# A change to a kernel

A Trainium2 kernel in raw Bass. Each change is traced through the code before it is run; then its result is given, and at the end why.

## The inputs

The reference program's inputs, by name, type and shape:

~~~text
x: float32 [4, 512, 128]
ctx_1024: float32 [4, 77, 128]
itok_BxS_0_1023: int32 [4, 512]
itok_BxS2_0_2047: int32 [4, 77]
mask_Bx1xSxS2_if1: int32 [4, 1, 512, 77]
L0_xattn_W_out: float32 [128, 128]
L0_xattn_b_out: float32 [128]
L0_ffn_W1: float32 [8, 128, 512]
L0_ffn_b1: float32 [8, 512]
L0_ffn_W2: float32 [8, 512, 128]
L0_ffn_b2: float32 [8, 128]
L0_ffn_Wr: float32 [128, 8]
L0_ffn_br: float32 [8]
L1_xattn_W_q: float32 [128, 128]
L1_xattn_b_q: float32 [128]
L1_xattn_W_k: float32 [128, 128]
L1_xattn_b_k: float32 [128]
L1_xattn_W_v: float32 [128, 128]
L1_xattn_b_v: float32 [128]
L1_ffn_router_w: float32 [128, 8]
L1_ffn_router_b: float32 [8]
L1_ffn_sw1: float32 [128, 256]
L1_ffn_sb1: float32 [256]
L1_ffn_sw2: float32 [256, 128]
L1_ffn_sb2: float32 [128]
L1_ffn_rw1: float32 [8, 128, 256]
L1_ffn_rb1: float32 [8, 256]
L1_ffn_rw2: float32 [8, 256, 128]
L1_ffn_rb2: float32 [8, 128]
L2_xattn_q1_w: float32 [128, 128]
L2_xattn_q2_w: float32 [128, 128]
L2_xattn_kv1_w: float32 [256, 128]
L2_xattn_kv2_w: float32 [256, 128]
L2_xattn_proj_w: float32 [128, 128]
L2_xattn_proj_b: float32 [128]
L2_xattn_norm_w: float32 [128]
L2_xattn_lambda_1: float32 [1, 16, 1, 1]
L2_xattn_lambda_2: float32 [1, 16, 1, 1]
L2_ffn_Wg: float32 [128, 8]
L2_ffn_bg: float32 [8]
L2_ffn_W1: float32 [8, 128, 512]
L2_ffn_b1: float32 [8, 512]
L2_ffn_W2: float32 [8, 512, 128]
L2_ffn_b2: float32 [8, 128]
L3_xattn_Wqkv: float32 [384, 128]
L3_xattn_Wout: float32 [128, 128]
L3_xattn_b_out: float32 [128]
L3_xattn_Wgate: float32 [128, 128]
L3_xattn_b_gate: float32 [128]
L3_xattn_gamma: float32 [128]
L3_xattn_beta: float32 [128]
L3_ffn_rms_weight: float32 [128]
L3_ffn_gate_w: float32 [8, 128]
L3_ffn_w1: float32 [8, 448, 128]
L3_ffn_w2: float32 [8, 128, 448]
L3_ffn_w3: float32 [8, 448, 128]
~~~

## The kernel

This version passes the check below. Parts that the changes do not touch are left out, as marked.

~~~python
from contextlib import ExitStack
import numpy as np
import concourse.bass as bass
from concourse import mybir
F32 = mybir.dt.float32
F32R = mybir.dt.float32r
I32 = mybir.dt.int32
U32 = mybir.dt.uint32
ALU = mybir.AluOpType
ACT = mybir.ActivationFunctionType
AX = mybir.AxisListType
P = 128
B, S, K, D = 4, 512, 77, 128
# ... lines 14 to 16 left out
H, HD = 16, D // 16
RG, HR = 4, 4
# ... lines 19 to 28 left out
BLOCKS = [(g, FIRST_HALF[g], 0) for g in range(4)] + [(g, SECOND_HALF[g], 1) for g in range(4)]
# ... lines 30 to 73 left out
def build(nc, x_in, par_in, mask_in, w_in, out, sorted_rows_of, sorted_y):
# ... lines 75 to 77 left out
    def under(name, widths, skip=()):
        with ExitStack() as freed:
            tensors = []
            for i, n in enumerate(widths):
# ... lines 82 to 93 left out
        def at(self, n):
            return self.base + n
    def sem(name, total=1):
        return Signal(name, total)
    with ctx:
# ... lines 99 to 112 left out
        q_stack_2, key_stack_1 = under("stack_a", [4 * 512, HR * RG * K], skip=[2 * NT * ROW])
        key_pieces_a = under("key_pieces_a", [HR * K, HR * K], skip=[2 * NT * ROW + 4 * 512 + RG * HR * K])
# ... lines 115 to 121 left out
        q_stack_1, key_stack_0 = under("stack_b", [4 * 512, RG * HR * K], skip=[6 * B * HR * K])
        key_piece_b = under("key_piece_b", [HR * K], skip=[2 * B * HR * K + 4 * 512])[0]
        key_piece_c = under("key_piece_c", [HR * K], skip=[6 * B * HR * K + 4 * 512 + RG * HR * K])[0]
# ... lines 125 to 127 left out
        regB = sb("regB", [P, 11264])
# ... lines 129 to 132 left out
        vwide = sb("vwide", [P, 3, B, RG, 32])
# ... lines 134 to 157 left out
        max_rows = score_flat[:, 0:4 * P].rearrange("p (j g c) -> p j g c", j=TG, g=RG)
# ... lines 159 to 232 left out
        def sync_program(sp, last_x_done, x_dones, sparse_sync):
            for g in range(NG):
                if g == 1:
                    sp.dma_start(par[:, 0:NPAR_FIRST], par_in[:, 0:NPAR_FIRST]).then_inc(par_in_1, 16)
                sp.dma_start(X[:, TG * g:TG * g + TG, :], x_in[:, TG * g:TG * g + TG, :]).then_inc(x_loaded[g], 16)
            sp.dma_start(qb[:, 0:NT * K].bitcast(I32), mask_in).then_inc(mask_loaded, 16)
            sp.dma_start(par[:, NPAR_FIRST:NPAR], par_in[:, NPAR_FIRST:NPAR]).then_inc(par_in_2, 16)
            for f in ("L0f", "L1f"):
                if f == "L1f":
                    sp.wait_ge(const_ready, 1)
                    for s in ("L2f", "L3f"):
                        for e in range(E + 1):
                            r0, r1 = e * REGION, min((e + 1) * REGION, SORTED)
                            sp.dma_start(sorted_rows_of[s][r0:r1, :].rearrange("(n p) c -> p n c", p=P),
                                         empty_row[:, :].unsqueeze(1).to_broadcast([P, (r1 - r0) // P, ROW])).then_inc(emptied[s], 16)
                    sp.wait_ge(x_dones[0].sem, x_dones[0].at(NT))
                w1, w3, w2 = views(f)
                rows = FFNS[f]["rows"]
                for i in range(3):
                    e0, e1 = third(f, i)
                    sp.dma_start(w1[:, e0:e1, :], w_in[f][0][:, e0:e1, :]).then_inc(w_loaded[f][i], 16)
                    sp.dma_start(w2[0:rows, e0:e1, :, :], w_in[f][1][:, e0:e1, :, :]).then_inc(w_loaded[f][i], 16)
            for tiles_sync in sparse_sync:
                tiles_sync(sp)
            for g in range(NG):
                sp.wait_ge(last_x_done.sem, last_x_done.at(TG * (g + 1)))
                sp.dma_start(out[:, TG * g:TG * g + TG, :], X[:, TG * g:TG * g + TG, :]).then_inc(stored, 16)
            sp.wait_ge(stored, 16 * NG)
        kv_first = {}
        def kv_stage(tag):
# ... lines 263 to 285 left out
            def tensor_keys(pe):
                if first_k:
                    pe.wait_ge(kv_read.sem, kv_read.at(first_k))
                for i, w in enumerate(keysW):
# ... lines 290 to 341 left out
            def vector_keys(v, st):
                for i, w in enumerate(keysW):
# ... lines 344 to 384 left out
            def vector_blocks(v, st, which):
                for i in which:
                    n, j0, j1 = first_vb + i, VB * i, min(VB * i + VB, NBLK)
                    v.wait_ge(kv_psum.sem, kv_psum.at(in_psum - total + n + 1))
                    if wide:
                        w = WIDE[i]
                        nc.vector.tensor_tensor(vwide[0:w, i, :, :, :], PS[0:w, bank(n), :].rearrange("p (b g c) -> p b g c", b=B, g=RG),
                                                pc("head_cols", w)[:, 32 * i:32 * i + 32].unsqueeze(1).unsqueeze(1).to_broadcast([w, B, RG, 32]),
# ... lines 393 to 428 left out
            def vector_low(v, g):
                cols = slice(g * 512, g * 512 + 512)
                v.wait_ge(kv_first["upper"].sem, kv_first["upper"].at(g + 1))
                nc.vector.tensor_tensor(x_low[:, cols], xnT[:, cols], x_up[:, cols].bitcast(F32), ALU.subtract)\
                    .then_inc(kv_first["q_ready"].sem, 1)
# ... lines 434 to 437 left out
        def norm_stage(tag, x_ready, twice=False, post=None, before=None):
# ... lines 439 to 454 left out
            def vector_functions(v, st):
                def statistics(g):
                    c = slice(TG * g, TG * g + TG)
# ... lines 458 to 511 left out
            def pool_group(p, g):
                c = slice(TG * g, TG * g + TG)
# ... lines 514 to 537 left out
            def transpose_group(pe, g, at=None):
# ... lines 539 to 544 left out
                if g >= 2 and at is None:
                    read = upper_ready or xT_ready
                    pe.wait_ge(read.sem, read.at(g - 1))
# ... lines 548 to 560 left out
            def scalar_group(a, g, at=None):
                a.wait_ge(xT_psum.sem, xT_psum.at(g + 1))
                cols = slice(g * 512, g * 512 + 512)
# ... lines 564 to 577 left out
        def proj_stage(tag, xT_ready, ff):
# ... lines 579 to 584 left out
            q_ready = sem("q_ready", NG if tag == "L3x" else 0)
            def bank(i):
                return {"L1x": (2, 3, 6, 7)[i % 4], "L2x": (0, 2, 6, 6)[i // 2 % 4] + i % 2, "L3x": 4 + i % 2}[tag]
            def tensor_group(pe, g):
                pe.wait_ge(xT_ready.sem, xT_ready.at(g + 1))
                for s in range(n):
                    i = n * g + s
                    if i == 0 and tag != "L3x":
                        read, n_read = ff["hidden_read"]
                        pe.wait_ge(read.sem, read.at(n_read))
# ... lines 595 to 610 left out
            if tag == "L2x":
# ... lines 612 to 616 left out
                def vector_group(v, g):
                    for s in range(2):
                        c = slice(g * 512, g * 512 + 512)
# ... lines 620 to 628 left out
            def scalar_upper(a, g):
                c = slice(g * 512, g * 512 + 512)
                a.wait_ge(q_sum.sem, q_sum.at(g + 1))
                nc.scalar.activation(x_up[:, c], qb[:, c], ACT.Copy).then_inc(q_up.sem, 1)
            def lower(v, g):
                c = slice(g * 512, g * 512 + 512)
                v.wait_ge(q_up.sem, q_up.at(g + 1))
                nc.vector.tensor_tensor(x_low[:, c], qb[:, c], x_up[:, c].bitcast(F32), ALU.subtract)\
                    .then_inc(q_ready.sem, 1)
            def rotate(v, g, banks):
                c = slice(g * 512, g * 512 + 512)
# ... lines 640 to 645 left out
            return dict(tensor_group=tensor_group, project=project, scalar_upper=scalar_upper, lower=lower, rotate=rotate,
                        used=q_used, ready=q_ready, per=1)
        def key_stage(tag, sets, kv):
            kb = kb_of[tag]
            key_halves = halves_of[tag][:, 0:2 * sets * B * K].rearrange("p (s u n) -> p s u n", s=sets, u=2)
            kb_ready = sem("kb_ready", 4 * sets)
# ... lines 652 to 656 left out
            def pool_key_halves(p, st):
                if tag == "L0x":
                    p.wait_ge(par_in_1, 16)
                else:
                    keys, n_keys = kv["kT_ready"]
                    p.wait_ge(keys.sem, keys.at(n_keys))
                for s in range(sets):
                    src, (up, low) = kv["keysT"][s], (key_halves[:, s, i, :] for i in range(2))
                    if tag == "L3x":
                        nc.gpsimd.tensor_scalar(low, src, float(HD) ** -0.5, None, ALU.mult).then_inc(p_step, st.one())
                        p.wait_ge(p_step, st.n)
                        src = low
                    nc.gpsimd.tensor_scalar(up.bitcast(F32R), src, 1.0, None, ALU.mult).then_inc(p_step, st.one())
                    p.wait_ge(p_step, st.n)
                    nc.gpsimd.tensor_tensor(low, src, up, ALU.subtract).then_inc(p_step, st.one())
                p.wait_ge(p_step, st.n)
            def pool_spread(p, part):
                for s in range(sets):
# ... lines 675 to 681 left out
        def wide_stage(tag, q_ready, kv, nm, lead, frees, route):
            sets = 2
            passes = B * sets
            steps = 3 * passes
            scale = float(HD) ** -0.5
            kb = kb_of[tag]
            ky = key_stage(tag, sets, kv)
            kb_ready = ky["ready"]
            q = [(x_up, x_low), (q2_up, q2_low)]
            def q_stack(i):
                return q_stacks[i % 3][:, :].rearrange("p (r n) -> p r n", r=RG)
            def key_stack(i, r):
                if i % 3 == 2:
                    return key_stack_2[r][:, :]
                return key_stacks[i % 3][:, r * HR * K:(r + 1) * HR * K]
            stack_rows = [sem(f"stack_rows{n}", 16 * 24 * len(range(n, passes, 3))) for n in range(3)]
            stack_ones = [sem(f"stack_ones{n}", 16 * RG) for n in range(3)]
            stack_shift = sem("stack_shift", 16 * RG * passes)
            max_psum = sem("maxima_psum", 8 * passes)
            max_read = sem("maxima_read", 8 * passes)
            rows_ready = sem("maxima_split", passes)
            turn_psum = sem("maxima_turned", passes)
            shift_ready = sem("shift", passes)
            prod_ready = sem("products", 2 * steps)
            exp_ready = sem("wide_exp", 2 * steps)
            sums_psum = sem("wide_sums", steps)
            rec_ready = sem("wide_reciprocal", passes)
            sums_used = sem("wide_sums_used", passes)
            att_ready = sem("attended", B)
            sq_ready = sem("squares", B)
            ss_psum = sem("square_sums", B)
            ss_read = sem("square_sums_read", B)
            rms_ready = sem("rms", B)
            y_psum = sem("wide_y", B)
            x_done = sem("x_done", NT)
            cleared = sem("maxima_rows_cleared", 1)
            constants = sem("wide_constants", 1)
            biased = sem("x_biased", NG)
            def pairs(i, ps):
                return [("max", 8 * i + p) for p in ps] if i < passes else []
            def finished(i):
                return i // 2 - 1 if i >= 2 and i % 2 == 0 else None
            def extras(n):
                i, k = divmod(n, 3)
                b = finished(i)
                parts = [[], [], [], []]
                if k == 0:
                    parts[0] += pairs(i + 1, (3,))
                    parts[1] += pairs(i + 1, (4,))
                    parts[3] += pairs(i + 1, (5,))
                if k == 1:
                    parts[0] += pairs(i + 1, (6,))
                    parts[1] += pairs(i + 1, (7,))
                    if i + 1 < passes:
                        parts[3].append(("turn", i + 1))
                    if b is not None:
                        parts[3].append(("ss", b))
                if k == 2:
                    parts[0] += pairs(i + 2, (0,))
                    parts[1] += pairs(i + 2, (1,))
                    if b is not None:
                        parts[2].append(("y", b))
                    parts[3] += pairs(i + 2, (2,))
                for kind in ("rows", "logits", "ranks"):
                    if route["due"](kind, n) is not None:
                        parts[2].append((kind, route["due"](kind, n)))
                return parts
            def of_step(n):
                parts = extras(n)
                own = [[("prod", 2 * n + h)] if n < steps else [] for h in range(2)]
                return own[0] + parts[0] + own[1] + parts[1] + parts[2] + parts[3]
            head = [("max", p) for p in range(8)] + [("turn", 0)] + [("max", 8 + p) for p in range(3)]
            uses = head + [use for n in range(steps + 3) for use in of_step(n)]
            freed = {"prod": (exp_ready, 1), "max": (max_read, 1), "turn": (shift_ready, 1), "ss": (ss_read, 1), "y": (x_done, TG),
                     "rows": (route["rows_read"], 1), "logits": (route["logits_read"], 1), "ranks": (route["ranks_read"], 1)}
            def bank_of(use):
                return 2 * (uses.index(use) % 3)
            def wait_for_banks(pe, use):
                at = uses.index(use)
                if at >= 3:
                    kind, n = uses[at - 3]
                    free, each = freed[kind]
# ... lines 764 to 769 stand in the diff
                    sp.wait_ge(kb_ready.sem, kb_ready.at(2 * sets if b == 0 else 4 * sets))
                    if i >= 3:
                        sp.wait_ge(prod_ready.sem, prod_ready.at(6 * (i - 2)))
                    for m, u_k in enumerate((0, 0, 1)):
                        for r in range(RG):
# ... lines 775 to 789 stand in the diff
                def shift_rows(i):
                    sp.wait_ge(shift_ready.sem, shift_ready.at(i + 1))
                    for r in range(RG):
# ... lines 793 to 810 stand in the diff
                    i, p = divmod(u, 8)
                    j, h = divmod(p, 2)
                    pe.wait_ge(*loaded_rows(i))
                    for r in (2 * h, 2 * h + 1):
                        last = nc.tensor.matmul(PS[:, bank_of(("max", u)) + r % 2, 0:HR * K], q_stack(i)[0:96, r, j * P:j * P + P],
                                                key_stack(i, r)[0:96, :], start=True, stop=True)
                    last.then_inc(max_psum.sem, 1)
                def turn(i):
                    pe.wait_ge(rows_ready.sem, rows_ready.at(i + 1))
                    for j in range(TG):
                        last = nc.tensor.transpose(PS[:, bank_of(("turn", i)), j * P:j * P + P], max_rows[:, j, :, :].rearrange("p g c -> p (g c)"), ident)
                    last.then_inc(turn_psum.sem, 1)
                def products(n, h):
                    i, k = divmod(n, 3)
                    w, at = WIDE[k], WIDE_AT[k]
                    if k == 0 and h == 0:
                        pe.wait_ge(stack_shift.sem, stack_shift.at(16 * RG * (i + 1)))
                        pe.wait_ge(stack_ones[i % 3].sem, stack_ones[i % 3].at(16 * RG))
                    for r in (2 * h, 2 * h + 1):
                        last = nc.tensor.matmul(PS[0:w, bank_of(("prod", 2 * n + h)) + r % 2, :], key_stack(i, r)[0:96 + 2 * HR, at:at + w],
                                                q_stack(i)[0:96 + 2 * HR, r, :], start=True, stop=True)
                    last.then_inc(prod_ready.sem, 1)
                def values(n):
                    i, k = divmod(n, 3)
                    if k == 0 and i:
                        pe.wait_ge(sums_used.sem, sums_used.at(i))
                    pe.wait_ge(exp_ready.sem, exp_ready.at(2 * (n + 1)))
                    w = WIDE[k]
                    for r in range(RG):
                        nc.tensor.matmul(PS[32 * r:32 * r + 32, 6, :], vwide[0:w, k, i // sets, r, :], hT[0:w, n % 2, r, :],
                                         start=k == 0, stop=k == 2)
                def sums(n):
                    k = n % 3
                    w = WIDE[k]
                    for r in range(RG):
                        last = nc.tensor.matmul(PS[32 * r:32 * r + 32, 7, :], pc("head_cols", w)[:, 32 * k:32 * k + 32], hT[0:w, n % 2, r, :],
                                                start=k == 0, stop=k == 2)
                    last.then_inc(sums_psum.sem, 1)
                def square_sums(b):
                    pe.wait_ge(sq_ready.sem, sq_ready.at(b + 1))
                    for j in range(TG):
                        last = nc.tensor.matmul(PS[:, bank_of(("ss", b)), j:j + 1], w_sq[:, j * P:j * P + P], pc("ones")[:, 0:1], start=True, stop=True)
                    last.then_inc(ss_psum.sem, 1)
                def project(b):
                    pe.wait_ge(att_ready.sem, att_ready.at(b + 1))
                    pe.wait_ge(constants.sem, constants.at(1))
                    for j in range(TG):
                        last = nc.tensor.matmul(PS[:, bank_of(("y", b)), j * P:j * P + P], w_att[:, j * P:j * P + P], pc("L2x_wo"), start=True, stop=True)
                    last.then_inc(y_psum.sem, 1)
                def do(use):
                    kind, n = use
                    wait_for_banks(pe, use)
                    if kind == "max":
                        maxima(n)
                    elif kind == "prod":
                        products(*divmod(n, 2))
                    elif kind == "turn":
                        turn(n)
                    elif kind == "ss":
                        square_sums(n)
                    elif kind == "y":
                        project(n)
                    elif kind == "rows":
                        route["tensor_rows"](pe, n, bank_of(use))
                    elif kind == "logits":
                        route["tensor_logits"](pe, n, bank_of(use))
                    else:
                        route["tensor_ranks"](pe, n, bank_of(use))
                read, n_read = kv["all_read"]
                pe.wait_ge(read.sem, read.at(n_read))
                for read, n_read in frees:
                    pe.wait_ge(read.sem, read.at(n_read))
                lead["transpose_group"](pe, 3)
                lead["project"](pe, 2)
                for use in head:
                    if use == ("max", 0):
                        pe.wait_ge(q_ready.sem, q_ready.at(2 * sets))
                    if use == ("turn", 0):
                        lead["project"](pe, 3)
                    do(use)
# ... lines 891 to 905 left out
            def vector(v, st):
                def maxima(u):
                    i, p = divmod(u, 8)
                    if i >= passes:
                        return
                    j, h = divmod(p, 2)
# ... lines 912 to 923 left out
                    m = maxima_of.rearrange("p j (g h) -> p j g h", g=RG)
                    up = max_rows[:, :, :, 0:HR]
                    nc.vector.tensor_copy(up.bitcast(F32R), m).then_inc(v_step, st.one())
                    v.wait_ge(v_step, st.n)
                    nc.vector.tensor_tensor(max_rows[:, :, :, HR:2 * HR], m, up, ALU.subtract).then_inc(rows_ready.sem, 1)
                def divide(i):
                    s = i % sets
                    v.wait_ge(rec_ready.sem, rec_ready.at(i + 1))
                    quotient = (w_first, w_second)[s]
                    nc.vector.tensor_tensor(w_check, PS[:, 7, :], w_rec, ALU.mult).then_inc(v_step, st.one())
                    if s == 0:
                        ins = nc.vector.tensor_tensor(quotient, PS[:, 6, :], w_rec, ALU.mult)
                    else:
                        ins = nc.vector.scalar_tensor_tensor(quotient, PS[:, 6, :], lam[:, 0:1], w_rec, ALU.mult, ALU.mult)
                    ins.then_inc(sums_used.sem, 1)
                    v.wait_ge(v_step, st.n)
                def correct(i):
                    b, s = divmod(i, sets)
                    quotient = (w_first, w_second)[s]
                    v.wait_ge(sums_used.sem, sums_used.at(i + 1))
                    nc.vector.scalar_tensor_tensor(quotient, w_check, 2.0, quotient, ALU.subtract, ALU.mult).then_inc(v_step, st.one())
                    if s == 0:
                        return
                    v.wait_ge(v_step, st.n)
                    if b:
                        v.wait_ge(y_psum.sem, y_psum.at(b))
                        v.wait_ge(ss_psum.sem, ss_psum.at(b))
                    nc.vector.tensor_tensor(w_att, w_second, w_first, ALU.subtract).then_inc(att_ready.sem, 1)
                    v.wait_ge(att_ready.sem, att_ready.at(b + 1))
                    nc.vector.tensor_tensor(w_sq, w_att, w_att, ALU.mult).then_inc(sq_ready.sem, 1)
                def mean_squares(b):
                    v.wait_ge(ss_psum.sem, ss_psum.at(b + 1))
                    if b:
                        v.wait_ge(rms_ready.sem, rms_ready.at(b))
                    nc.vector.tensor_scalar(oss[:, :], PS[:, bank_of(("ss", b)), 0:TG], 1.0 / D, RMS_EPS, ALU.mult, ALU.add).then_inc(ss_read.sem, 1)
                def finish(b):
                    v.wait_ge(biased.sem, biased.at(b + 1))
                    v.wait_ge(rms_ready.sem, rms_ready.at(b + 1))
                    v.wait_ge(y_psum.sem, y_psum.at(b + 1))
                    for j in range(TG):
                        t = TG * b + j
                        nc.vector.scalar_tensor_tensor(X[:, t, :], PS[:, bank_of(("y", b)), j * P:j * P + P], osr[:, j:j + 1], X[:, t, :], ALU.mult, ALU.add)\
                            .then_inc(x_done.sem, 1)
                lead["lower"](v, 1)
                for p in range(11):
                    maxima(p)
                    if p in (3, 7):
                        lead["lower"](v, p // 4 + 2)
                for n in range(steps + 3):
                    i, k = divmod(n, 3)
                    b = finished(i)
                    route["vector_step_first"](v, st, n, bank_of)
                    if k == 0:
                        for p in (3, 4, 5):
                            maxima(8 * (i + 1) + p)
                    if k == 1:
                        maxima(8 * (i + 1) + 6)
                        maxima(8 * (i + 1) + 7)
                        if i:
                            divide(i - 1)
                            correct(i - 1)
                        if b is not None:
                            mean_squares(b)
                    if k == 2:
                        maxima(8 * (i + 2))
                        maxima(8 * (i + 2) + 1)
                        if b is not None:
                            finish(b)
                        maxima(8 * (i + 2) + 2)
                    route["vector_step"](v, st, n)
            def scalar(a, st):
                def exps(n, h):
                    w = WIDE[n % 3]
                    a.wait_ge(prod_ready.sem, prod_ready.at(2 * n + h + 1))
                    if n >= 2:
                        a.wait_ge(sums_psum.sem, sums_psum.at(n - 1))
                    bank = bank_of(("prod", 2 * n + h))
                    nc.scalar.activation(hT[0:w, n % 2, 2 * h:2 * h + 2, :], PS[0:w, bank:bank + 2, :], ACT.Exp, scale=scale).then_inc(exp_ready.sem, 1)
                def shift(i):
                    a.wait_ge(turn_psum.sem, turn_psum.at(i + 1))
                    if i:
                        a.wait_ge(stack_shift.sem, stack_shift.at(16 * RG * i))
                    nc.scalar.activation(shiftT[:, :], PS[:, bank_of(("turn", i)), :], ACT.Copy).then_inc(shift_ready.sem, 1)
                def reciprocal(i):
                    a.wait_ge(sums_psum.sem, sums_psum.at(3 * (i + 1)))
                    if i:
                        a.wait_ge(sums_used.sem, sums_used.at(i))
                    nc.scalar.activation(w_ln, PS[:, 7, :], ACT.Ln).then_inc(a_step, st.one())
# ... lines 1012 to 1017 stand in the diff
                    if n < steps:
                        if n % 3 == 2 and n // 3 + 1 < passes:
# ... lines 1020 to 1025 stand in the diff
                        route["scalar_rows"](a, route["due"]("rows", n), bank_of(("rows", route["due"]("rows", n))))
            def pool_early(p, st):
                p.wait_ge(par_in_2, 16)
                ky["whole"](p, st)
                nc.gpsimd.memset(max_rows, 0.0).then_inc(cleared.sem, 1)
                nc.gpsimd.tensor_copy(minus_head[:, :], pc("minus_head")).then_inc(p_step, st.one())
                nc.gpsimd.tensor_scalar(pc("L2x_wo"), pc("L2x_wo"), pc("L2x_norm"), None, ALU.mult).then_inc(p_step, st.one())
                p.wait_ge(p_step, st.n)
                p.sem_inc(constants.sem, 1)
            def pool(p, st):
                def power(b):
                    p.wait_ge(ss_read.sem, ss_read.at(b + 1))
                    if b:
                        p.wait_ge(x_done.sem, x_done.at(TG * b))
                    nc.gpsimd.tensor_tensor(osr[:, :], oss[:, :], mhalf[:, 0:TG], ALU.pow).then_inc(rms_ready.sem, 1)
                for g in range(NG):
                    xs = X[:, TG * g:TG * g + TG, :]
                    p.wait_ge(nm["xn_ready"].sem, nm["xn_ready"].at(TG * (g + 1)))
                    nc.gpsimd.tensor_tensor(xs, xs, pc("L2x_bias").unsqueeze(1).to_broadcast([P, TG, D]), ALU.add).then_inc(biased.sem, 1)
                for b in range(B):
                    power(b)
                    if b < B - 1:
                        route["pool_power"](p, b)
                    if b == B - 2:
                        route["pool_scatter"](p, 0, range(4 * TG))
            return dict(tensor=tensor, vector=vector, scalar=scalar, pool=pool, pool_early=pool_early, sync=sync, x_done=x_done)
        def attention_stage(tag, q_ready, q_per, kv, after_nm, route=None, plain_ready=None, own=None):
            kb = kb_of[tag]
            sets = 1
            units = NT
            scale = {"L0x": float(D) ** -0.5, "L3x": 1.0}[tag]
            ky = key_stage(tag, sets, kv)
            kb_ready = ky["ready"]
            scores_ready = sem("scores", units)
            scores_used = sem("scores_used", units)
            to_shift = sem("to_shift", units)
            shifted = sem("shifted", units)
            exp_ready = sem("exp", units)
            pT_psum = sem("pT_psum", 3 * units)
            pT_ready = sem("pT", 3 * units)
            o_psum = sem("o_psum", units)
            sums_ready = sem("sums", units)
            o_back = sem("o_back", units)
            o_used = sem("o_used", units)
            o_ready = sem("o", NT)
            oT_psum = sem("oT_psum", NT)
            oT_ready = sem("oT", NT)
            y_psum = sem("y_psum", NT)
            x_done = sem("x_done", NT)
            if tag == "L3x":
                g_tanh = sem("gate_tanh", NT)
                diff_ready = sem("attended_less_xn", NT)
                residual = sem("residual", NT)
            groups = [range(i, min(i + 4, NBLK)) for i in range(0, NBLK, 4)]
            def tile_of(u):
                return u // sets
            lag = 2
            iterations = units + lag + (2 if tag == "L3x" else 1)
            next_group_at, next_logits_at, next_lower_at = ({8: 0, 12: 1}, {9: 0, 13: 1}, {12: 0, 15: 1}) if tag == "L0x" else ({}, {}, {})
            uses = []
            for u in range(iterations):
                g = route["logits_group"](u) if route else None
                if u < units:
                    uses += [("exps", 3 * u), ("exps", 3 * u + 1)]
                if g is not None:
                    uses.append(("rows", g))
                if 0 < u <= units:
                    uses.append(("back", u - 1))
                if u < units:
                    uses.append(("exps", 3 * u + 2))
                if g is not None:
                    uses.append(("logits", g))
                if route and route["ranks_part"](u) is not None:
                    uses.append(("ranks", route["ranks_part"](u)))
                if own and u in own["group_at"]:
                    uses.append(("own", own["group_at"][u]))
                if own and u in own["project_at"]:
                    uses += [("q", 2 * own["project_at"][u]), ("q", 2 * own["project_at"][u] + 1)]
                if u in next_group_at:
                    uses.append(("next", next_group_at[u]))
            turn_of = {use: i for i, use in enumerate(uses)}
            def bank_of(use):
                return 4 + turn_of[use] % 2
            def wait_for_bank(pe, use):
# ... lines 1110 to 1113 left out
                free = {"exps": pT_ready, "rows": route and route["rows_read"], "logits": route and route["logits_read"],
                        "ranks": route and route["ranks_read"], "back": o_used, "own": own and own["read"], "q": own and own["q_used"],
# ... lines 1116 to 1119 left out
            def after_unit(u):
                d = u - (sets - 1) - lag
                return d // sets if d >= 0 and d % sets == 0 and d // sets < NT else None
            def tensor(pe):
                def scores(u):
                    t, s = tile_of(u), u % sets
                    b = t // TG
                    pe.wait_ge(q_ready.sem, q_ready.at(q_per * (b + 1)))
                    pe.wait_ge(kb_ready.sem, kb_ready.at(2 * sets if b == 0 else 4 * sets))
                    if u:
                        pe.wait_ge(scores_used.sem, scores_used.at(u))
                    c = slice(t * P, t * P + P)
                    for i, (half, u_k) in enumerate(((x_up, 0), (x_up, 1), (x_low, 0))):
                        for r in range(RG):
                            dims = slice(r * P // RG, (r + 1) * P // RG)
                            last = nc.tensor.matmul(PS[:, r, 0:HR * K], half[dims, c], kb[dims, s, u_k, b, :, :],
# ... lines 1136 to 1147 left out
                def weighted(u):
                    b = tile_of(u) // TG
                    for j, (g, _, half) in enumerate(BLOCKS):
                        if j % 4 == 0:
                            pe.wait_ge(pT_ready.sem, pT_ready.at(3 * u + j // 4 + 1))
                        slot, c = slice(32 * (g % 4), 32 * (g % 4) + 32), g // 4 * P
                        last = nc.tensor.matmul(PS[slot, 6, c:c + P], vblk[0:BW, b, j, :],
                                                hT[0:BW, u % 2, j // 4, (j % 4) * P:(j % 4) * P + P],
                                                start=half == 0, stop=half == 1 or g == NTRIO - 1)
# ... lines 1157 to 1176 left out
                read, n_read = kv["all_read"]
                pe.wait_ge(read.sem, read.at(n_read))
# ... lines 1179 to 1230 left out
            def vector(v, st):
                def maxima(u, between=None):
                    t = tile_of(u)
                    v.wait_ge(scores_ready.sem, scores_ready.at(u + 1))
                    ps = PS[:, 0:RG, 0:HR * K].rearrange("p r (h k) -> p r h k", h=HR)
                    dst = score[:, u % 3, :, :]
                    dst4 = dst.rearrange("p (r h) k -> p r h k", r=RG)
# ... lines 1238 to 1242 left out
                    nc.vector.tensor_tensor(dst4, ps, other.unsqueeze(1).unsqueeze(1).to_broadcast([P, RG, HR, K]), op)\
# ... lines 1244 to 1248 left out
                def normalise(u):
                    t, s = tile_of(u), u % sets
# ... lines 1251 to 1358 left out
            def pool(p, st):
# ... lines 1360 to 1364 left out
                for t in range(NT):
# ... lines 1366 to 1373 left out
                    g, left = divmod(t - 7, TG)
# ... lines 1375 to 1383 left out
        def single_stage(tag, q_ready, kv, after_nm, nm, pj):
# ... lines 1385 to 1391 left out
            def tensor(pe):
                def scores(b):
                    pe.wait_ge(q_ready.sem, q_ready.at(b + 1))
# ... lines 1395 to 1401 left out
                read, n_read = kv["all_read"]
                pe.wait_ge(read.sem, read.at(n_read))
# ... lines 1404 to 1517 left out
                        nc.tensor.matmul(PS[:, 7, i * P:i * P + P], pc("before"), oh, start=True, stop=True)
# ... lines 1519 to 1684 left out
        def sparse_route(tag, x_ready):
# ... lines 1686 to 1690 left out
            step_of = {
                "L2f": dict(statistics=(8, 14, 20, 26), apply=(9, 15, 21), rows=(10, 16, 22), logits=(11, 17, 23), read=(12, 18, 24),
                            choose=(18, 24), second=(19, 25), ranks=(20, 26), place=(21,)),
                "L3f": dict(statistics=(6, 10, 14, 18), apply=(7, 11, 15), logits=(8, 12, 16), read=(9, 13, 17),
# ... lines 1695 to 1744 left out
                nc.tensor.matmul(place, pc("before"), onehots[:, :, t0:t1, :], start=True, stop=False)
# ... lines 1746 to 1750 left out
                    nc.tensor.matmul(within, pc("before"), onehots[:, :, t0:t1, :], start=True, stop=False)
                    last = nc.tensor.matmul(within, pc("ones"), earlier_sum[:, :, t0:t1, :], start=False, stop=True)
                last.then_inc(ranks_psum.sem, 1)
            def scalar_rows(a, g, bank):
# ... lines 1755 to 1757 left out
                c = slice(t0, t1)
                nc.scalar.activation(xnT[:, t0 * P:t1 * P], PS[:, bank, 0:(t1 - t0) * P], ACT.Copy, scale=scale).then_inc(rows_read.sem, 1)
                nc.scalar.activation(rows[:, 1, c, 0:D], rows[:, 0, c, 0:D], ACT.Copy).then_inc(second_ready.sem, 1)
            def statistics(v, st, g):
                t0, t1 = groups[g]
                c = slice(t0, t1)
# ... lines 1764 to 1872 left out
            def vector_step_first(v, st, n, bank_of):
                if due("place", n) is not None:
                    place(v, st, due("place", n), bank_of(("ranks", due("place", n))))
                if due("read", n) is not None:
                    read_logits(v, st, due("read", n), bank_of(("logits", due("read", n))))
# ... lines 1878 to 1892 left out
            def vector_start(v, st, u, bank_of):
                if due("read", u) is not None:
                    read_logits(v, st, due("read", u), bank_of(("logits", due("read", u))))
# ... lines 1896 to 1901 left out
            def pool_power(p, g):
                c = slice(*groups[g])
# ... lines 1904 to 1919 left out
            def pool_tile(p, st, t):
                g, left = divmod(t - 8, TG)
# ... lines 1922 to 2013 left out
        def sparse_stage(tag, ro, kv=None, after_nm=None, keys=None):
# ... lines 2015 to 2058 left out
            def sync(sp):
                SPE = mybir.EngineType.SP
                def load_pack(i):
                    if i >= 4:
                        sp.wait_ge(y_ready.sem, y_ready.at(i - 3))
                    sp.dma_start(pack_slots[:, i % 4, :], w_in[tag][0][:, bass.ds(experts[i], 1), :].rearrange("p o c -> p (o c)"))\
                        .then_inc(pack_loaded[i % 4].sem, 16)
                def load_rows(i):
                    if i >= 8:
                        sp.wait_ge(y_scattered[i % 4].sem, y_scattered[i % 4].at(32 * (i // 4 - 1)))
                    sp.dma_start(x_slots[:, i % 8, :, :], sorted_x[bass.ds(starts[i], SLOTS), :].rearrange("(j p) c -> p j c", p=P))\
                        .then_inc(x_slot_loaded[i % 8].sem, 16)
                experts, starts = {}, {}
                def load_places(i0, i1):
                    for kind, where, most in ((0, experts, E - 1), (1, starts, SORTED - SLOTS)):
                        got = values(tile_at[0:1, kind, i0:i1], SPE, most, sp, ro["tiles_ready"])
                        where.update(zip(range(i0, i1), got))
# ... lines 2076 to 2079 left out
                sp.wait_ge(ro["scattered"].sem, ro["scattered"].at(16 * 2 * NT))
# ... lines 2081 to 2094 left out
                for i in range(4):
                    sp.wait_ge(y_scattered[i].sem, y_scattered[i].at(32 * per_pack[i]))
                for g in range(NG):
                    sp.dma_start(y_back[:, 0, TG * g:TG * g + TG, :], y_rows(0, g)).then_inc(y_back_loaded[g].sem, 16)
            def tensor(pe):
# ... lines 2100 to 2106 left out
                def hidden(i):
# ... lines 2108 to 2110 left out
                    up, low = (xT_slots[:, i % 2, u, :] for u in range(2))
                    for k in range(chunks):
# ... lines 2113 to 2115 left out
                        for m in range(mats):
                            w_up, w_low_half = (halves[:, i % 2, m, u, k * rows:(k + 1) * rows] for u in range(2))
                            dst = PS[0:rows, 3 * m + h_banks[n % n_banks], 0:SLOTS]
                            nc.tensor.matmul(dst, w_up, up, start=True, stop=False)
                            nc.tensor.matmul(dst, w_up, low, start=False, stop=False)
                            last = nc.tensor.matmul(dst, w_low_half, up, start=False, stop=True)
# ... lines 2122 to 2142 left out
            def scalar(a, st):
# ... lines 2144 to 2150 left out
                def upper_weights(i):
# ... lines 2152 to 2154 left out
                    for m, w in enumerate(firsts(i)):
# ... lines 2156 to 2198 left out
            def vector(v, st):
                def lower(i):
                    v.wait_ge(xT_up.sem, xT_up.at(i + 1))
                    up, low = xT_slots[:, i % 2, 0, :].bitcast(F32), xT_slots[:, i % 2, 1, :]
                    if gated:
                        nc.vector.scalar_tensor_tensor(low, PS[:, x_bank, 0:SLOTS], pc("L3f_rms"), up, ALU.mult, ALU.subtract)\
                            .then_inc(xT_low.sem, 1)
                    else:
                        nc.vector.tensor_tensor(low, PS[:, x_bank, 0:SLOTS], up, ALU.subtract).then_inc(xT_low.sem, 1)
# ... lines 2208 to 2250 left out
            def combine(v, st, g):
                c = slice(TG * g, TG * g + TG)
# ... lines 2253 to 2259 left out
            def pool(p, st):
# ... lines 2261 to 2267 left out
                for i in range(TILES):
# ... lines 2269 to 2277 left out
                    if i == 15 and kv:
                        keys["halves"](p, st)
                    if i in (17, 19) and kv:
                        keys["spread"](p, (i - 17) // 2)
# ... lines 2282 to 2284 left out
        def ffn_stage(tag, nm, ro, kv=None, after_nm=None):
# ... lines 2286 to 2302 left out
            y_psum = sem("y_psum", steps)
# ... lines 2304 to 2307 left out
            def hidden_of(pe, n, ks=range(chunks)):
# ... lines 2309 to 2313 left out
                cols = slice(g * 512, g * 512 + 512)
# ... lines 2315 to 2454 left out
            def split_weights(p, st, e):
# ... lines 2456 to 2459 left out
                for m, w in enumerate(ws):
                    nc.gpsimd.tensor_copy(halves[:, e % 2, m, 0, :], w[:, e, :]).then_inc(p_step, st.one())
                p.wait_ge(p_step, st.n)
                for m, w in enumerate(ws):
# ... lines 2464 to 2469 left out
            def lower(p, g):
                p.wait_ge(upper_ready.sem, upper_ready.at(g + 1))
                p.wait_ge(logits_read.sem, logits_read.at(g + 1))
                cols = slice(g * 512, g * 512 + 512)
# ... lines 2474 to 2494 left out
        def bound_vector(v, st, b):
            v.wait_ge(mask_loaded, 16)
            tiles = slice(TG * b, TG * b + TG)
# ... lines 2498 to 2511 left out
        def after(sm, base=0):
# ... lines 2513 to 2521 left out
        for layer in range(4):
            tag = f"L{layer}x"
            next_norm = {}
            if layer == 0:
                kv = kv_stage(tag)
                nm = norm_stage(tag, x_ready)
                kv_first.update(upper=nm["upper_ready"], q_ready=sem("x_lower", NG))
# ... lines 2529 to 2541 left out
                own = dict(start=None, group_at={3: 2, 5: 3}, project_at={}, scalar_at={}, power_at={2: 2, 4: 3}, vector=own_vector,
                           read=nm["upper_ready"], q_used=None, banks_free=(nm["upper_ready"], 2),
                           transpose_group=nm["transpose_group"], scalar_group=nm["scalar_group"], pool_group=nm["pool_group"])
                at = attention_stage(tag, kv_first["q_ready"], 1, kv, next_norm, own=own)
# ... lines 2546 to 2570 left out
            else:
# ... lines 2572 to 2575 left out
                if layer == 2:
                    add(dict(pool=lambda p, st, k=keys: k["early"](p, st)))
                own = lead = None
                if layer == 3:
# ... lines 2580 to 2597 left out
                    own = dict(start=own_start, group_at={2: 2, 6: 3}, project_at={3: 2, 7: 3}, scalar_at={4: 2, 8: 3}, power_at={1: 2, 4: 3}, vector=own_vector,
                               read=nm["ready"], q_used=pj["used"], banks_free=(pj["used"], 4), pool_plain=nm["pool_plain"],
# ... lines 2600 to 2655 left out
                if layer >= 2:
                    route_x = {}
                    route = sparse_route(f"L{layer}f", lambda v, t, r=route_x: r["ready"](v, t))
                    if layer == 2:
                        at = add(wide_stage(tag, pj["ready"], kv, nm, lead, [ff["hidden_read"], ff["sums_read"]], route))
                        sparse_syncs.append(at["sync"])
                        keys.update(early=at["pool_early"])
                    else:
                        at = add(attention_stage(tag, pj["ready"], pj["per"], kv, next_norm, route, nm["plain_ready"], own))
                        keys.update(whole=at["pool_keys"], halves=at["pool_key_halves"], spread=at["pool_spread"])
# ... lines 2666 to 2673 left out
            keys = {}
# ... lines 2675 to 2688 left out
            else:
                ff = sparse_stage(tag, route, kv, norm_after_ffn, keys)
# ... lines 2691 to 2696 left out
        def _(sp):
            sync_program(sp, ff["x_done"], x_dones, sparse_syncs)
# ... lines 2699 to 2725 left out
    at = (np.arange(n_out, dtype=np.float64) + 0.5) * inv - 0.5
# ... lines 2727 to 2732 left out
def tables():
# ... lines 2734 to 2738 left out
    half = HD // 2
# ... lines 2740 to 2742 left out
    cos = np.cos(ang)[:, d % half].T
    sin = np.sin(ang)[:, d % half].T * np.where(d < half, -1.0, 1.0)[:, None]
    heads = np.arange(P)[:, None] // HD == np.arange(H)[None, :]
    def mask_of(j):
        g, first, half = BLOCKS[j]
        own = first + np.arange(BW)
        own = np.where(own // (TRIO * K) == g, own, -1)
        if half:
# ... lines 2751 to 2756 left out
    before = np.arange(P)[:, None] < np.arange(P)[None, :]
# ... lines 2758 to 2760 left out
    for i, (at, w) in enumerate(zip(WIDE_AT, WIDE)):
        head_cols[0:w, i] = head_of[at:at + w, None] == np.arange(32)[None, :] // HD
    return dict(minus_head=minus_head, head_cols=head_cols.reshape(P, -1), ident=np.eye(P), heads=heads.reshape(P, RG, HR).sum(axis=1), headsc=heads * float(HD) ** -0.5, hmask=hmask, wrap=wrap, before=before, ones=np.ones((P, P)), cos=cos, sin=sin, tbias=tb,
# ... lines 2764 to 2769 left out
def kernel(**inp):
# ... lines 2771 to 2805 left out
    for name, (at, n) in COLUMN.items():
# ... lines 2807 to 2815 left out
        at = 0
# ... lines 2817 to 2835 left out
    for f, ws in w.items():
        for i, m in enumerate(ws):
# ... lines 2838 to 2848 left out
~~~

## The check

Each version is built for the chip and then run in the instruction-level simulator with its race detector on. The run must end, and the outputs must be finite and agree with the reference within bounds. A version can fail by a data race, a semaphore race, a deadlock, NaN or inf, wrong values, a read of memory that it has not written, or a refusal by the build. The simulator fills memory that was never written with NaN and refuses most reads of bytes that still belong to an earlier tile. The race detector takes semaphore waits and drains, with what follows from them, as order. Queue order serves between TensorE's matmuls and transposes, except in the row-tile case below; on another engine it does not order a compute instruction's write after an earlier compute instruction's read, whatever the distance. It also counts as data races, when nothing orders them, two engines on one PSUM bank and 32-partition quadrant, reads included; two matmuls from different row tiles of one tiling mode into one bank and quadrant; and two Pool instructions in which different Q7 cores both read or both write the same 16 partitions, the cores being counted from each operand's start partition. A wait on an engine's compute instruction covers its earlier compute instructions. Most reads of SBUF or PSUM bytes last written under another tensor's name are refused, padding included.

## Change 1, to the kernel above

~~~diff
--- before.py
+++ after.py
@@ -764,6 +764,17 @@
                     pe.wait_ge(free.sem, free.at(each * (n + 1)))
             def loaded_rows(i):
                 return stack_rows[i % 3].sem, stack_rows[i % 3].at(16 * 24 * (i // 3 + 1))
+            def queries(a, i):
+                b, s = divmod(i, sets)
+                up, low = q[s]
+                if i >= 3:
+                    a.wait_ge(prod_ready.sem, prod_ready.at(6 * (i - 2)))
+                a.wait_ge(q_ready.sem, q_ready.at(sets * b + s + 1))
+                for m, half in enumerate((up, low, up)):
+                    for r in range(RG):
+                        dims, at = slice(32 * r, 32 * r + 32), slice(32 * m, 32 * m + 32)
+                        nc.scalar.dma_start(q_stack(i)[at, r, :].bitcast(F32), half[dims, 512 * b:512 * b + 512].bitcast(F32))\
+                            .then_inc(stack_rows[i % 3].sem, 16)
             def sync(sp):
                 def keys(i):
                     b, s = divmod(i, sets)
@@ -775,15 +786,6 @@
                             dims, at = slice(32 * r, 32 * r + 32), slice(32 * m, 32 * m + 32)
                             sp.dma_start(key_stack(i, r)[at, :].bitcast(F32), kb[dims, s, u_k, b, :, :].rearrange("p h k -> p (h k)").bitcast(F32))\
                                 .then_inc(stack_rows[i % 3].sem, 16)
-                def queries(i):
-                    b, s = divmod(i, sets)
-                    up, low = q[s]
-                    sp.wait_ge(q_ready.sem, q_ready.at(sets * b + s + 1))
-                    for m, half in enumerate((up, low, up)):
-                        for r in range(RG):
-                            dims, at = slice(32 * r, 32 * r + 32), slice(32 * m, 32 * m + 32)
-                            sp.dma_start(q_stack(i)[at, r, :].bitcast(F32), half[dims, 512 * b:512 * b + 512].bitcast(F32))\
-                                .then_inc(stack_rows[i % 3].sem, 16)
                 def ones(n):
                     for r in range(RG):
                         sp.dma_start(key_stack(n, r)[96:96 + 2 * HR, :].bitcast(F32), minus_head[0:2 * HR, :].bitcast(F32)).then_inc(stack_ones[n].sem, 16)
@@ -793,18 +795,18 @@
                         sp.dma_start(q_stack(i)[96:96 + 2 * HR, r, :].bitcast(F32), shiftT[32 * r:32 * r + 2 * HR, :].bitcast(F32)).then_inc(stack_shift.sem, 16)
                 sp.wait_ge(constants.sem, constants.at(1))
                 ones(1)
-                for (read, n_read), load in zip(frees, (keys, queries)):
-                    sp.wait_ge(read.sem, read.at(n_read))
-                    load(0)
+                read, n_read = frees[0]
+                sp.wait_ge(read.sem, read.at(n_read))
+                keys(0)
                 ones(0)
                 keys(1)
-                queries(1)
+                read, n_read = frees[1]
+                sp.wait_ge(read.sem, read.at(n_read))
                 ones(2)
                 shift_rows(0)
                 for i in range(2, passes + 1):
                     if i < passes:
                         keys(i)
-                        queries(i)
                     shift_rows(i - 1)
             def tensor(pe):
                 def maxima(u):
@@ -1012,6 +1014,10 @@
                     a.wait_ge(a_step, st.n)
                     nc.scalar.activation(w_rec, w_ln, ACT.Exp, scale=-1.0).then_inc(rec_ready.sem, 1)
                 nc.scalar.preload_act_table_set("natural_log_exp_and_others")
+                read, n_read = frees[1]
+                a.wait_ge(read.sem, read.at(n_read))
+                queries(a, 0)
+                queries(a, 1)
                 lead["scalar_group"](a, 3)
                 shift(0)
                 for n in range(steps + 3):
@@ -1020,6 +1026,8 @@
                             shift(n // 3 + 1)
                         exps(n, 0)
                         exps(n, 1)
+                    if n % 3 == 1 and n // 3 + 2 < passes:
+                        queries(a, n // 3 + 2)
                     if n % 3 == 0 and 0 < n <= steps:
                         reciprocal(n // 3 - 1)
                     if route["due"]("rows", n) is not None:
~~~

### Trace

Step 1. The hunks in order.
- Hunk 1 adds `queries(a, i)` at `wide_stage` level. It waits on `prod_ready` for i >= 3 and on `q_ready`, then issues 12 `nc.scalar.dma_start` into `q_stack(i)` rows 0:96, each adding 16 to `stack_rows[i % 3]`.
- Hunk 2 deletes the sync version, which had no `prod_ready` wait of its own.
- Hunk 3 rewrites the sync prologue: `frees[0]`, `keys(0)`, `ones(0)`, `keys(1)`, then `frees[1]`, `ones(2)`. The loop loses `queries(i)`.
- Hunk 4 puts a `frees[1]` wait and `queries` 0 and 1 on ScalarE before `lead["scalar_group"](a, 3)`.
- Hunk 5 issues `queries(n // 3 + 2)` at n % 3 == 1.

Step 2. Is every pass loaded exactly once? `passes = B * sets` = 8. The prologue gives 0 and 1; n = 1, 4, 7, 10, 13, 16 give 2 to 7; n = 19, 22 and 25 fail `n // 3 + 2 < passes`. Each pass gets 12 key DMAs and 12 query DMAs, so 24 * 16 = 384, which is what `loaded_rows` expects.

Step 3. Can two queues on one `stack_rows` semaphore meet a wait wrongly? The Trainium skill's DMA page says a shared semaphore may be filled early by a later DMA. For slot 0, pass 0 waits for 384 and pass 3 for 768. Pass 3's keys wait `prod_ready.at(6 * (3 - 2))` = 6, and the new `queries(a, 3)` also waits for 6. Those six products follow on PE the maxima of pass 0, which waited for 384. No increment of pass 3 can therefore help pass 0. For pass 6 the threshold is 24, the end of pass 3, with the same result. The moved wait replaces the one that `keys(i)` used to give on sync.

Step 4. Is the overwritten stack free for i >= 3? `q_stack(3)` was read by maxima 0 to 7 and by products of pass 0. The sixth product's increment covers earlier PE instructions. `shift_rows` writes partitions 96:104 while queries write 0:96, so these are disjoint. `shift_rows(i)` still follows `keys(i)` on sync, with that wait intact.

Step 5. Are the sources ready? Pass i needs `q_ready` sets*b+s+1: 1, 2 for passes 0 and 1, 3 for pass 2, 8 for pass 7. The same thresholds stood on sync, so Activation gets the same edge from the producer. The operands are SBUF to SBUF, F32 on both sides, no cast, [32, 512] each; issuing from ACT is legal HWDGE.

Step 6. Can ScalarE block itself in the prologue? It now waits for `frees[1]` and `q_ready` 1 and 2 before `scalar_group(a, 3)`. PE waits for every entry of `frees` before `lead["transpose_group"](pe, 3)`, so `sums_read` cannot need that later group. VectorE begins this stage with `lead["lower"](v, 1)`, so group 0, counts 1 and 2, comes from before it; PE likewise does only projects 2 and 3 here. The composite `lead` functions are left out, but nothing printed makes group 0 need transpose group 3.

Step 7. Can ScalarE block itself later? At n = 1 it waits for `q_ready` 3, from `lower(v, 1)`, the first VectorE entry. At n = 7 and 16 it wants 5 and 8, from the lowers at p = 3 and 7, both before the step loop; `prod_ready` thresholds there are 12 and 30. At n = 7, `exps(7, 1)` already waited for 16; at n = 16 it waited for 34. PE needs pass 2 rows at step 2 in ("max", 16): the queries go out after `exps(1, 1)`, which needs only products of step 1. `keys(2)` on sync precedes `shift_rows(1)`, whose shift ScalarE does at n = 2. No cycle appears.

Step 8. What guarded the first writes into slots 0 and 1? On sync, queries(0) and (1) followed `constants`, `frees[0]` (`hidden_read`), `kb_ready` and `frees[1]`. On ScalarE only `frees[1]` and `q_ready` are explicit. Is `hidden_read` lost? `q_stack_1` shares "stack_b" with `key_stack_0`, for which sync waits on `hidden_read`. But `tensor_group` has `if i == 0 and tag != "L3x"`: `read, n_read = ff["hidden_read"]` and a PE wait before the projection that leads to `q_ready`. So `q_ready` >= 1 carries that order, provided the `ff` passed is the same one, which the printed call style suggests.

Step 9. `constants` and `kb_ready` are lost for passes 0 and 1. Pool's `split_weights` reads feed the hidden matmuls, so final `hidden_read` covers them. `pool_early` runs `ky["whole"]`, which uses `key_halves` and `kb`. The skip `6 * B * HR * K` = 7392 elements matches the `kb` areas, 4928 + 2464, and places `q_stack_1` beyond them if the base is `regB`. The places of `halves_of` and of `q_stacks[0]` are left out, so an overlap there cannot be excluded or shown.

Step 10. Does `queries(2)` lack `constants` too? It follows `shift(0)`, hence `turn_psum`, maxima of pass 0, the keys of pass 0, and sync's `constants` wait. It is ordered.

Step 11. `keys(1)` and `ones(0)` now precede the `frees[1]` wait. `ones(0)` touches the same tensor as `keys(0)`, which already ran on `frees[0]` alone. `keys(1)` writes `key_stack_1` rows 0:96, and `ones(1)` wrote rows 96:104 of the same columns before either wait. That indicates an area not held by the `sums_read` users, unless an old tensor there used fewer than 97 partitions, which the left-out lines would settle. `ones(2)` and `keys(2)` still follow `frees[1]`.

Step 12. Do later users of `x_up` and `q2_up` still see the reads finished? The query DMAs' completion still feeds `stack_rows`, which PE waits on before maxima, so any order derived from PE is kept.

Step 13. Weighing. Counts, reuse and progress close. The riskiest access is ScalarE's first write into `q_stack_1`, closed for the hidden buffers by PE's `ff["hidden_read"]` wait in `tensor_group`. What remains is a possible race on memory formerly guarded by `constants` or by the later position of `keys(1)`; no printed line shows one. A pass is forecast.

Verdict before the run: it passes the check (chance of passing: 69 in 100).

### Result

The version passed the check. It also gave the right result on a Trainium2 chip.

## Why change 1 passed

A near version failed with a data race:

~~~text
RaceCondition: Single-core race (core 0)
WRITE(key_piece_b0) without proper synchronization with prior op READ(regB) which is PE instruction #2266, but this WRITE is only synchronized with PE instructions through #2246. The current op is SDMA packets on HWDGE queue of SP (qSPDynamicHW) engines 0,1,2,3,4,5,6,7 (#69 on engine 0).
Prior Instruction I-4712 :  PE Matmult out=[dt.float32@PS_set+2944:[[4096, 128], [1, 128]]] in=[dt.float32@regB_set+4480:[[11264, 128], [1, 128]], dt.float32@hT_set+2944:[[4096, 128], [1, 128]]] start_tensor_calc=False stop_tensor_calc=True tile_size=(128, 128) tile_position=(0, 0)  update:S[y_psum]++1
[cut]
~~~

From that version to this one:

~~~diff
--- before.py
+++ after.py
@@ -801,4 +801,6 @@
                 ones(0)
                 keys(1)
+                read, n_read = frees[1]
+                sp.wait_ge(read.sem, read.at(n_read))
                 ones(2)
                 shift_rows(0)
~~~

The change takes `queries` off the SP queue, and `frees[1]` used to be waited on just before `queries(0)`. In `wide_stage` the call passes `[ff["hidden_read"], ff["sums_read"]]`, so `frees[1]` is `sums_read`. One write that also stood behind that wait is `ones(2)`, the first write into the third key stack, whose pieces are `under` allocations over older data.

This version keeps `read, n_read = frees[1]` and `sp.wait_ge(read.sem, read.at(n_read))` before `ones(2)`. The near version lacks those two lines. Its message names a write of `key_piece_b0` on the SP queue against PE #2266, which reads `regB` and increments `y_psum`; the write is ordered only through PE #2246. The message gives engines 0 to 7. `ones` moves `2 * HR` = 8 partitions, so k = 8 by the DMA page, whereas a 32-partition `keys` load would get 16. `shift_rows` also moves 8 partitions, but into a query stack, and `ones(0)` and `ones(1)` come before the place of the added wait, so the writer is `ones(2)`.

`key_piece_b` skips 2464 + 2048 = 4512 elements and spans 308; the matmul reads 4480 to 4607. The base is left out, but if it is `regB` these overlap, as the message says. The rule, that a write into reused memory must be ordered after the earlier reads of it, is what the message reports as broken. In the earlier kernel the `zip(frees, (keys, queries))` loop supplied that wait.

The trace in hindsight. The forecast was right. Step 11 holds the deciding fact: "`ones(2)` and `keys(2)` still follow `frees[1]`". It passes over it without saying which old readers that wait protects, and step 13 names another access, the ScalarE write into `q_stack_1`, as riskiest. So the reason found is only part of the real one. The counts 384, 7392, thresholds 12 and 30, and waits 16 and 34 recount correctly. Steps 6, 8 and 9 lean on left-out `lead`, `ff` and `split_weights` lines, and step 9 on an assumed `regB` base. The pass settles, for the simulator, the doubts of steps 9 and 11 about `constants` and the earlier `keys(1)`.

To carry over. When loads move from one DMA-issuing queue to another, check that every write left behind on the old queue into reused memory is still ordered after the earlier reads of it that the wait in front of the moved loads covered, here `ones(2)` after `sums_read`.
